# A change to a kernel

A Trainium2 kernel in raw Bass. Each change is traced through the code before it is run; then its result is given, and at the end why.

## The inputs

From the reference program:

~~~python
kernel_name = 'mk_adaln_d1_jaxref_r8_c24b73'
~~~

The reference program's inputs, by name, type and shape:

~~~text
L0_attn_x: float32 [4, 512, 256]
L0_attn_wq: float32 [256, 256]
L0_attn_wk: float32 [256, 256]
L0_attn_wv: float32 [256, 256]
L0_attn_wo: float32 [256, 256]
L0_ffn_gate_w: float32 [32, 256]
L0_ffn_gate_up_proj: float32 [32, 192, 256]
L0_ffn_down_proj: float32 [32, 256, 96]
L0_ffn_shared_gate_w: float32 [512, 256]
L0_ffn_shared_up_w: float32 [512, 256]
L0_ffn_shared_down_w: float32 [256, 512]
L0_ffn_shared_expert_gate_w: float32 [1, 256]
L0_c: float32 [4, 256]
L0_wmod: float32 [256, 1536]
~~~

## The kernel

This version passes the check below. Parts that the changes do not touch are left out, as marked.

~~~python
from contextlib import ExitStack
import concourse.bass as bass
from concourse import mybir
ALU = mybir.AluOpType
ACT = mybir.ActivationFunctionType
AXX = mybir.AxisListType.X
F32 = mybir.dt.float32
F32R = mybir.dt.float32r
I32 = mybir.dt.int32
U32 = mybir.dt.uint32
P = 128
B, S, D = 4, 512, 256
H, HD = 16, 16
KD = D // P
TJ = S // P
NT = B * TJ
G = 4
NG = H // G
E, TOPK, DM, DS = 32, 4, 96, 512
CAP = P + B * S
MT = B * S * TOPK // P + E
ROW = D + 2
SKIP = 1 << 20
NY = B * S * TOPK
EPS = 1e-5
XP = 8
# ... lines 27 to 33 stand in the diff
    def did(self, ins):
        ins.then_inc(self.sem, 1)
        self.n += 1
    def wait(self):
        self.eng.wait_ge(self.sem, self.n)
    def then(self, ins):
        self.did(ins)
        self.wait()
# ... lines 42 to 49 stand in the diff
            "WEIGHTS": 25, "RANKED": 26, "SLOTS": 27, "ENDED": 28}
    WHEN_LAST = {"NORM": (10, 10, 11, 11), "TOP": 16, "EXPERTS": 16, "SHIFT": 16, "EXPS": 17, "ONE": 17, "CHOICE": 17, "BEFORE": 18,
                 "WEIGHTS": 19, "RANKED": 20, "SLOTS": 20, "ENDED": 21}
    def __init__(self, b, kinds, used):
        self.b, self.kinds = b, kinds
        self.att, self.pre, self.post, self.mod, self.fill = (kind in kinds for kind in ("att", "pre", "post", "mod", "fill"))
        self.next = "next" in kinds
        self.uses, self.places = {}, {}
        if b < 0:
            for n, name in enumerate(self.LEAD):
                self.take(name, n % 2, used)
        elif self.att:
            half = 0
            for name, place in (self.FIRST if self.mod else self.LAST if self.fill else self.MIDDLE).items():
                if self.next or not name.startswith("NT"):
# ... lines 65 to 69 left out
    def at(self, name, place):
        return name in self.places and self.places[name][-1] == place
# ... lines 72 to 75 left out
        if place not in places:
# ... lines 77 to 83 left out
class Finish(Turn):
    CHAIN = {1: ("WO0", "WO1"), 6: ("HT0", "HT1"), 7: ("LOG",), 10: ("RANK", "CNT"), 15: ("TAB",)}
# ... lines 86 to 100 left out
class Late(Turn):
    BANKS = (4, 5, 0, 1)
    def __init__(self, b, used):
        super().__init__(b, {"late"}, used)
        s = B - 1
        self.shared = [f"SD0@{s - 1}", f"SD1@{s - 1}", f"SU0@{s}", f"SU1@{s}", f"SG2@{s}", f"SU2@{s}", f"SG3@{s}", f"SU3@{s}", f"SD0@{s}", f"SD1@{s}"]
        for n, name in enumerate(self.shared):
            self.take(name, self.BANKS[n % 4], used)
def adaln_moe_kernel(nc, x_in, wq, wk, wv, wo, gate, up, down, sgate, sup, sdown, c_in, wmod_in, out):
    ctx = ExitStack()
    with ctx:
        def sb(name, shape, dt=F32):
            return ctx.enter_context(nc.sbuf_tensor(name, shape, dt))
        def sem(name):
            return ctx.enter_context(nc.semaphore(name))
# ... lines 116 to 124 left out
        q_rows, k_rows, probs, v_ext, h2_even, mod_rows, up_sb, down_sb, comb = overlay(
# ... lines 126 to 128 left out
            [("comb", [P, NT, TOPK * D], F32)])
# ... lines 130 to 136 left out
        xn, y_sb = overlay([("xn", [P, TJ, D], F32)], [("y_sb", [P, 2 * YP, D], F32)])
        o_norm, e_hid, e_hidT = overlay(
            [("o_norm", [P, S // 32, 32], F32)], [("e_hid", [P, 2, 2 * DM], F32), ("e_hidT", [DM, 2, 2 * P], F32)])
        hT, o_rows, neg_max, h2T, xe, e_silu = overlay(
            [("hT", [P, KD, S], F32), ("o_rows", [P, S // 32, 32], F32), ("neg_max", [TJ * G, P], F32), ("h2T", [P, B - 1, KD, S], F32)],
            [("xe", [P, 2 * XP, ROW], F32), ("e_silu", [P, 2, 2 * DM], F32)])
# ... lines 143 to 145 left out
        x = sb("x", [P, NT * D])
        wq_sb, wk_sb, wv_sb = (sb(n, [P, KD, D]) for n in ("wq_sb", "wk_sb", "wv_sb"))
        wo_g = sb("wo_g", [P, B * KD * D])
        mod_b = sb("mod_b", [P, B * 3 * D])
# ... lines 150 to 159 left out
        bn = sb("bn", [P, NT, 6])
        mv = sb("mv", [P, NT, 2])
        rstd = sb("rstd", [P, NT])
        nmr = sb("nmr", [P, NT])
# ... lines 164 to 166 left out
        veps = sb("veps", [P, NT])
        mhalf = sb("mhalf", [P, NT])
# ... lines 169 to 172 left out
        thr_i, thr_f = sb("thr_i", [P, NT], I32), sb("thr_f", [P, NT])
        tile_i, tile_f = sb("tile_i", [P, 1], I32), sb("tile_f", [P, 1])
        home = sb("home", [P, NT * TOPK], I32)
        tails = sb("tails", [P, NT, TOPK, 2])
        dest = sb("dest", [P, 2 * XP], I32)
# ... lines 178 to 182 left out
        sg = sb("sg", [P, NT])
        before = sb("before", [P, TJ + 1, E])
# ... lines 185 to 189 left out
        ps = ctx.enter_context(nc.psum_tensor("ps", [P, 8, 512], F32))
# ... lines 191 to 193 left out
        mod_ld, qkv_ld, w_ld, sh_ld = (sem(n) for n in ("mod_ld", "qkv_ld", "w_ld", "sh_ld"))
        up_ld = [sem(f"up_ld{i}") for i in range(2)]
        x_ld = [sem(f"x_ld{i}") for i in range(B)]
        pool_s, dve_s, consts = sem("pool_s"), sem("dve_s"), sem("consts")
        c_exp, c_ready, stats, rstd_s, nmr_s, modT_ps, modT_s = (
            sem(n) for n in ("c_exp", "c_ready", "stats", "rstd_s", "nmr_s", "modT_ps", "modT_s"))
        mod_rows_s, modd_s, mod_b_ld, wo_g_s, modT2_s = (sem(n) for n in ("mod_rows_s", "modd_s", "mod_b_ld", "wo_g_s", "modT2_s"))
        xn_ready = sem("xn_ready")
        misc_full = [sem(f"misc{m}_full") for m in range(6)]
        misc_free = [sem(f"misc{m}_free") for m in range(6)]
        q_clear, ones_ld = sem("q_clear"), sem("ones_ld")
        rows_ld = [sem(f"rows_ld{g}") for g in range(NG)]
        sc_full, max_done, maxrow = sem("sc_full"), sem("max_done"), sem("maxrow")
        st_full, exp_done, pv_done, o_free, oT_s = (sem(n) for n in ("st_full", "exp_done", "pv_done", "o_free", "oT_s"))
        stats2, pow_s, rstd2_s, tanh_s = sem("stats2"), sem("pow_s"), sem("rstd2_s"), sem("tanh_s")
        rows_done, ex_in, ex_out, chosen_s, slots_s = (
            sem(n) for n in ("rows_done", "ex_in", "ex_out", "chosen_s", "slots_s"))
        h2_norm, weights_s = (sem(n) for n in ("h2_norm", "weights_s"))
        disp = [sem(f"disp{j}") for j in range(TJ)]
        tcol_s, tab_s, pad_s = sem("tcol_s"), sem("tab_s"), sem("pad_s")
        xe_ld = [sem(f"xe_ld{i}") for i in range(XP)]
        t_full, t_done, u_full, esilu_s, hid_s, ht_full, ht_done, y_full, y_done = (
# ... lines 216 to 222 stand in the diff
        lead = Turn(-1, {"pre"}, used)
        turns = [Turn(0, {"att", "pre", "mod", "next"}, used)]
        for b in range(1, B):
            turns.append(Turn(b, {"att", "post", "fill"} if b == B - 1 else {"att", "pre", "post"} if b == B - 2 else
                              {"att", "pre", "post", "next"}, used))
        fin = Finish(B, used)
        turn_of = dict(zip(range(-1, B + 1), [lead, *turns, fin]))
        all_uses = list(used)
        late = Late(B + 1, used)
        PAIRS = MT // 2
        WO_G_AT = (18, 20, 22, 26)
        ONE = P // G - 1
        def apart(eng):
            eng.sem_inc(passed, 1)
        def full(eng, t, name):
            m, n = t.use(name)
            eng.wait_ge(misc_full[m], n + 1)
            return ps[:, MISC[m], :]
        def frees(ins, t, name):
            ins.then_inc(misc_free[t.use(name)[0]], 1)
        def written(eng, t, name):
            m, n = t.use(name)
            eng.wait_ge(misc_free[m], n + 1)
# ... lines 246 to 248 left out
        def shared_turn(name):
            return fin if name in fin.uses else late
# ... lines 251 to 260 left out
        def _(sp):
            sp.dma_start(cT[:, :].rearrange("p (k b) -> p k b", k=KD), c_in.rearrange("(k p) b -> p k b", p=P)).then_inc(mod_ld, 16)
            sp.dma_start(wmod[:, :, 0:2 * D], wmod_in[:, 0:2 * D].rearrange("(k p) n -> p k n", p=P)).then_inc(mod_ld, 16)
            for w_d, w_s in ((wq, wq_sb), (wk, wk_sb), (wv, wv_sb)):
                sp.dma_start(w_s[:, :, :], w_d.rearrange("(k p) n -> p k n", p=P)).then_inc(qkv_ld, 16)
            def place_rows(t, c, g):
                n = t.b + 1
                m, u = t.use(f"QK{c}")
                sp.wait_ge(misc_free[m], u + 1)
                above(sp, st_full, 64 * (n - 2) + 16 * g + 16 if n >= 2 else 0)
                rows = (q_rows, k_rows)[c % 2]
                for i in range(G):
                    at = 32 * i + HD * (g % 2)
                    sp.dma_start(rows[32 * i:32 * i + HD, n % 2, g, :], qk_raw[at:at + HD, c, :]).then_inc(rows_ld[g], 16)
            def max_rows(t, g):
                m, n = t.use(f"MAX{g}")
                sp.wait_ge(misc_free[m], n + 1)
                for qt in range(TJ):
                    sp.dma_start(q_rows[ONE:P:P // G, (t.b + (g + 1) // NG) % 2, (g + 1) % NG, qt * P:(qt + 1) * P],
                                 neg_max[G * qt:G * qt + G, :]).then_inc(maxrow, 16)
            def modulation_out():
                sp.wait_ge(mod_rows_s, 2)
                sp.dma_start(modd[:, :, :], mod_rows[:, :, :]).then_inc(modd_s, 16)
                sp.wait_ge(modd_s, 16)
                sp.dma_start(gate_b[:, :, :], modd[:, 0, :].partition_broadcast(P)).then_inc(mod_b_ld, 16)
                sp.dma_start(mod_b[:, :].rearrange("p (b n) -> p b n", b=B),
                             modd[:, 1:4, :].rearrange("b f d -> b (f d)").partition_broadcast(P)).then_inc(mod_b_ld, 16)
            def pad(first, last):
                for e in range(first, last):
                    sp.dma_start(xs[e * CAP:e * CAP + P, :], pad_rows[:, :]).then_inc(pad_s, 16)
            def turn(t):
                max_rows(t, 0)
                if t.pre:
# ... lines 294 to 301 left out
                elif t.pre:
                    place_rows(t, 1, 0)
                    place_rows(t, 1, 1)
                if t.pre:
                    pad(11 * t.b, 11 * t.b + 11)
                max_rows(t, 2)
                if t.pre:
# ... lines 309 to 312 left out
            sp.wait_ge(consts, 3)
            sp.wait_ge(q_clear, 1)
            sp.dma_start(k_rows[ONE:P:P // G, :, :, :].rearrange("p w g n -> p (w g n)"),
# ... lines 316 to 319 left out
            sp.dma_start(wmod[:, :, 2 * D:6 * D], wmod_in[:, 2 * D:6 * D].rearrange("(k p) n -> p k n", p=P)).then_inc(w_ld, 16)
            for w_d, w_s in ((wo, wo_sb), (gate, gate_sb)):
                sp.dma_start(w_s[:, :, :], w_d.rearrange("(k p) n -> p k n", p=P)).then_inc(w_ld, 16)
            max_rows(lead, 3)
            for w_d, w_s in ((sgate, sgate_sb), (sup, sup_sb), (sdown, sdown_sb)):
                sp.dma_start(w_s[:, :, :], w_d.rearrange("(k p) n -> p k n", p=P)).then_inc(sh_ld, 16)
# ... lines 326 to 328 left out
            def paced():
                above(sp, up_ld[parts % 2], 16 * (parts // 2))
            sp.wait_ge(pv_done, 4 * NG * B)
            n = E * 2 * DM // WP
            for k in range(KD):
                for w in range(WP):
                    paced()
                    sp.dma_start(up_sb[:, k * E * 2 * DM + w * n:k * E * 2 * DM + w * n + n],
                                 up[k * P:(k + 1) * P, w * n:w * n + n]).then_inc(up_ld[parts % 2], 16)
                    parts += 1
            for j in range(TJ):
                sp.wait_ge(disp[j], 16 * TOPK * (B - 1))
            n = E // 4 * D
            for w in range(4):
                paced()
                sp.dma_start(down_sb[:, w * n:w * n + n], down[:, w * n:w * n + n]).then_inc(up_ld[parts % 2], 16)
                parts += 1
            sp.wait_ge(pad_s, 16 * (E + 1))
# ... lines 347 to 353 stand in the diff
                    sp.dma_start(xe[:, 2 * r + half, :], xs[bass.ds(at, P), :]).then_inc(xe_ld[r], 16)
            for r in range(XP):
                load_pair(r, r)
            with sp.Fori(1, PAIRS // XP, 1) as i:
                for r in range(XP):
                    sp.wait_ge(y_out[r % YP], 32 * (XP // YP * (i - 1) + r // YP + 1))
                    apart(sp)
                    load_pair(XP * i + r, r)
            for r in range(YP):
                sp.wait_ge(y_out[r], 32 * (PAIRS // YP))
            for t in range(NT):
                sp.dma_start(comb[:, t, :], yk[t * P * TOPK:(t + 1) * P * TOPK, :].rearrange(
                    "(p k) d -> p (k d)", k=TOPK)).then_inc(comb_ld[t], 16)
        @block.gpsimd
        def _(pool):
# ... lines 369 to 374 left out
            st.did(pool.iota(thr_i[:, :], pattern=[[P, NT]], base=0, channel_multiplier=0))
            st.did(pool.iota(tile_i[:, :], pattern=[[0, 1]], base=0, channel_multiplier=1))
            st.did(pool.iota(home[:, :], pattern=[[P * TOPK, NT], [1, TOPK]], base=0, channel_multiplier=TOPK))
# ... lines 378 to 387 left out
            pool.sem_inc(consts, 1)
            def deviations(lo, hi, turn):
                pool.wait_ge(stats, turn)
                st.then(pool.tensor_scalar(veps[:, lo:hi], mv[:, lo:hi, 1], EPS, None, ALU.add))
# ... lines 392 to 396 left out
            deviations(TJ, NT, 2)
# ... lines 398 to 401 left out
            def scale_and_shift(t):
# ... lines 403 to 407 left out
                for half in range(2):
                    two = h2[p % 2][:, 2 * half:2 * half + 2, 0:D]
                    st.then(pool.tensor_tensor(two, two, mod_b[:, (3 * p + 1) * D:(3 * p + 2) * D].unsqueeze(1).to_broadcast([P, 2, D]), ALU.mult))
                    st.did(pool.tensor_tensor(two, two, mod_b[:, 3 * p * D:(3 * p + 1) * D].unsqueeze(1).to_broadcast([P, 2, D]), ALU.add))
            def dispatch(t):
# ... lines 413 to 415 left out
                for k in range(TOPK):
                    for j in range(TJ):
                        if k:
                            pool.wait_ge(disp[j], 64 * p + 16 * k)
                        st.then(pool.tensor_copy(h2[p % 2][:, j, D:D + 2], tails[:, bass.ds(TJ * p + j, 1), k, :]))
                        pool.indirect_dma_start(out=xs, out_offset=bass.IndirectOffsetOnAxis(
                            ap=slot_i[:, TOPK * j + k:TOPK * j + k + 1], axis=0), in_=h2[p % 2][:, j, :], in_offset=None).then_inc(disp[j], 16)
                    if k == 2 and t is turns[B - 1]:
                        deviations2(fin)
# ... lines 425 to 428 left out
                scale_and_shift(t)
                dispatch(t)
            scale_and_shift(fin)
            dispatch(fin)
            with pool.Fori(0, PAIRS // XP, 1) as i:
                for r in range(XP):
                    pool.wait_ge(y_done, XP * i + r + 1)
                    apart(pool)
                    for half in range(2):
                        n = 2 * r + half
# ... lines 439 to 450 stand in the diff
                act.dma_start(x[:, b * TJ * D:(b + 1) * TJ * D].rearrange("p (j d) -> p j d", d=D),
                              x_in[b].rearrange("(j p) d -> p j d", p=P)).then_inc(x_ld[b], 16)
            load_x(0)
            act.wait_ge(mod_ld, 32)
            act.activation(ctmp[:, :], cT[:, :], ACT.Exp, scale=-1.0).then_inc(c_exp, 1)
            for b in range(1, B):
                load_x(b)
            def normalise(t, js=range(TJ)):
                n = t.b + 1
                for j in js:
                    act.activation(xn[:, j, :], x[:, bass.ds((TJ * n + j) * D, D)], ACT.Identity,
                                   scale=rstd[:, bass.ds(TJ * n + j, 1)], bias=nmr[:, bass.ds(TJ * n + j, 1)]).then_inc(xn_ready, 1)
            def to_hT(t, name, n):
                k = int(name[2])
                frees(act.activation(hT[:, k, :], full(act, t, name), ACT.Identity,
                                     scale=modT[:, bass.ds((2 + k) * B + n, 1)], bias=modT[:, bass.ds(k * B + n, 1)]), t, name)
# ... lines 467 to 480 left out
            def negate_max(t, g):
                src = full(act, t, f"MAX{g}")
                above(act, maxrow, 64 * (NG * t.b + g + 1))
                frees(act.activation(neg_max[:, :], src[0:TJ * G, 0:P], ACT.Copy, scale=-1.0), t, f"MAX{g}")
            def copy_out(t, name, to, part=None):
                src = full(act, t, name)
                frees(act.activation(to, src if part is None else part(src), ACT.Copy), t, name)
            def second_norm(t, js):
# ... lines 489 to 493 left out
                for j in js:
                    act.activation(h2[p % 2][:, j, 0:D], x[:, bass.ds((TJ * p + j) * D, D)], ACT.Identity,
                                   scale=rstd2[:, j:j + 1], bias=nmr2[:, j:j + 1]).then_inc(h2_norm, 1)
            def h2T_out(t, k):
# ... lines 498 to 501 left out
                frees(act.activation(h2_columns(s, k), src, ACT.Identity, scale=modT2[:, bass.ds((2 + k) * B + s, 1)],
                                     bias=modT2[:, bass.ds(k * B + s, 1)]), t, f"HT{k}")
            def tanh_gate(s, c):
                name = f"SG{c}@{s}"
                t = shared_turn(name)
                src = full(act, t, name)
                k = 4 * s + c
                if k >= 2:
                    two = f"SU{(k - 2) % 4}@{(k - 2) // 4}"
                    written(act, shared_turn(two), two)
                act.activation(sh_tanh[:, c % 2, :], src, ACT.Tanh, scale=0.5).then_inc(tanh_s, 1)
            def expert_weights(t):
                act.wait_ge(ex_in, 2 * t.b)
                act.activation(ex[:, :, :], ex[:, :, :], ACT.Exp).then_inc(ex_out, 1)
                act.activation(sgt[:, :], lg[:, :, E], ACT.Exp, scale=-1.0).then_inc(ex_out, 1)
            def logits_out(t):
# ... lines 518 to 525 stand in the diff
                    if t.at(f"NT{k}", place):
                        to_hT(t, f"NT{k}", t.b + 2)
                    if t.at(f"V{k}", place):
                        values_out(t, k)
                    if t.at(f"HT{k}", place):
                        h2T_out(t, k)
# ... lines 532 to 537 stand in the diff
                    norms = t.WHEN_LAST["NORM"] if t.fill else t.WHEN["NORM"]
                    if place in norms:
                        second_norm(t, [j for j in range(TJ) if norms[j] == place])
                    if t.at("LOG", place):
                        logits_out(t)
                    if t.now("EXPS", place):
                        expert_weights(t)
            def turn(t):
                for g in range(NG):
                    for u in range(16):
# ... lines 548 to 550 left out
                        act.activation(probs[:, u % 8, :], ps[:, st_bank(t.b, g, u), :], ACT.Exp).then_inc(exp_done, 1)
# ... lines 552 to 574 left out
            negate_max(lead, 3)
# ... lines 576 to 579 left out
            finish(fin)
            def silu(q, r):
                act.wait_ge(u_full, q + 1)
                above(act, hid_s, q - 1)
                act.activation(e_silu[:, r % 2, :].rearrange("p (h n) -> p h n", h=2),
                               ps[:, 2 + r % 2, 0:4 * DM].rearrange("p (h n) -> p h n", h=2)[:, :, 0:DM], ACT.Silu).then_inc(esilu_s, 1)
            def result_out(q, r, i=0):
                act.wait_ge(y_full, q + 1)
                above(act, y_out[r % YP], 32 * (XP // YP * i + r // YP))
                y_at = 2 * (r % YP)
                act.activation(y_sb[:, y_at:y_at + 2, :].rearrange("p h d -> p (h d)"), ps[:, 6 + r % 2, :],
                               ACT.Copy).then_inc(y_done, 1)
            def hidden_out(q, r):
                act.wait_ge(ht_full, q + 1)
                above(act, y_full, q - 1)
                act.activation(e_hidT[:, r % 2, :], ps[0:DM, 4 + r % 2, 0:2 * P], ACT.Copy).then_inc(ht_done, 1)
# ... lines 596 to 602 left out
            for r in range(XP):
                slot(0, r, r, r)
            with act.Fori(1, PAIRS // XP, 1) as i:
                for r in range(XP):
                    slot(i, XP * i + r, r, XP)
            for r in range(3):
                slot(PAIRS // XP, PAIRS + r, r, XP, r)
            for c in (2, 3):
                tanh_gate(B - 1, c)
            for t in range(NT):
                act.wait_ge(x3_done, t + 1)
                b, j = divmod(t, TJ)
                act.dma_start(out[b, j * P:(j + 1) * P, :], x[:, t * D:(t + 1) * D]).then_inc(stored, 16)
            act.wait_ge(stored, 16 * NT)
        @block.tensor
        def _(pe):
            pe.wait_ge(mod_ld, 32)
            pe.wait_ge(c_ready, 1)
            for c in range(2 * KD):
                for k in range(KD):
                    mm = pe.matmul(ps[:, 0, c * B:(c + 1) * B], wmod[:, k, c * P:(c + 1) * P], cT[:, k * B:(k + 1) * B],
# ... lines 624 to 626 left out
            def claim(t, name):
                m, n = t.use(name)
                above(pe, misc_free[m], n)
                return ps[:, MISC[m], :]
# ... lines 631 to 637 left out
            def project_qk(t, c, halves=(0, 1)):
                if c == 0:
                    for k in range(KD):
                        if t.b < 1:
                            written(pe, t, f"TP{k}")
                        else:
                            written(pe, turn_of[t.b - 1], f"NT{k}")
# ... lines 645 to 658 left out
            def score(b, g, n, banks=SC):
# ... lines 660 to 664 left out
                pe.matmul(ps[:, banks[u % len(banks)], :], q_rows[32 * i:32 * i + ONE, b % 2, g, qt * P:(qt + 1) * P],
                          k_rows[32 * i:32 * i + ONE, b % 2, g, :], start=True, stop=True, tile_position=(32 * i, 0)).then_inc(sc_full, 1)
            def turn_max(t, g):
                pe.wait_ge(max_done, 64 * t.b + 16 * g + 32)
                bank = claim(t, f"MAX{g}")
                filled(pe.transpose(bank[0:TJ * G, 0:P], max_q[:, (g + 1) % 2, :, :].rearrange("p q i -> p (q i)"), ident[:, :]), t, f"MAX{g}")
            def scoreT(b, g, n):
# ... lines 672 to 682 left out
                else:
                    if b == 0 and u == 2:
                        written(pe, lead, "V1")
                    above(pe, exp_done, 64 * b + u - 2)
                pe.matmul(ps[:, st_bank(b, g, n), :], k_rows[32 * i:32 * i + 32, b % 2, g, kt * P:(kt + 1) * P],
                          q_rows[32 * i:32 * i + 32, b % 2, g, :], start=True, stop=True, tile_position=(32 * i, 0)).then_inc(st_full, 1)
            def values(b, g, kt):
                pe.wait_ge(exp_done, 64 * b + 16 * g + 4 * kt + 4)
                if kt == 0:
                    above(pe, o_free, NG * b + g)
                    for m in range(2):
                        written(pe, turn_of[b - 1], f"V{m}")
                for i in range(G):
                    mm = pe.matmul(ps[32 * i:32 * i + 32, O, :], v_ext[:, b % 2, kt, head(g, i), :], probs[:, (4 * kt + i) % 8, :],
# ... lines 697 to 717 left out
            def modulation_columns(t):
                bank = claim(t, "MODT")
# ... lines 720 to 723 left out
                filled(mm, t, "MODT")
            def logits(t):
                written(pe, t, "HT0")
                written(pe, t, "HT1")
# ... lines 728 to 746 left out
            def shared(name):
                t = shared_turn(name)
                s, c = int(name[4]), int(name[2])
                if name[1] == "D":
                    if c == 0:
                        written(pe, shared_turn(f"SU3@{s}"), f"SU3@{s}")
# ... lines 753 to 757 left out
                else:
                    bank = claim(t, name)
                    w = sgate_sb if name[1] == "G" else sup_sb
                    for k in range(KD):
                        mm = pe.matmul(bank, w[:, k, c * P:(c + 1) * P], h2_columns(s, k), start=(k == 0), stop=(k == KD - 1))
                filled(mm, t, name)
            def between(t, place):
                g = place // 8
                if place % 2 == 0:
                    if place % 8:
# ... lines 768 to 775 stand in the diff
                    if t.at(f"NT{k}", place):
                        tokens_to_columns(t, f"NT{k}", t.b + 2)
                    if t.halves(f"V{k}", place):
                        project_v(t, k, t.halves(f"V{k}", place))
                    if t.at(f"MOD{k}", place):
                        modulate(t, k)
                    if t.at(f"WO{k}", place):
                        project_o(t, k)
                    if t.at(f"HT{k}", place):
                        pe.wait_ge(h2_norm, TJ * t.b)
                        rows_to_columns(t, f"HT{k}", h2[(t.b - 1) % 2], k)
# ... lines 787 to 792 stand in the diff
                    logits(t)
                if t.at("RANK", place):
                    ranks(t)
            def tokens_to_columns(t, name, n):
                pe.wait_ge(xn_ready, TJ * n + TJ)
                rows_to_columns(t, name, xn, int(name[2]))
            def turn(t):
                for g in range(NG):
                    step = 2 if g < 2 or t.pre else 4
                    for u in range(0, 16, step):
# ... lines 803 to 839 left out
            turn_max(lead, 3)
# ... lines 841 to 848 left out
            finish(fin)
# ... lines 850 to 857 left out
            def turn_rows(i, q, r):
                pe.wait_ge(xe_ld[r], 32 * i + 32)
                above(pe, t_done, q - 1)
                for half in range(2):
                    for k in range(KD):
                        mm = pe.transpose(ps[:, r % 2, (2 * half + k) * P:(2 * half + k + 1) * P],
                                          xe[:, 2 * r + half, k * P:(k + 1) * P], ident[:, :])
                mm.then_inc(t_full, 1)
            def widen(q, r, es):
# ... lines 867 to 871 left out
                for half in range(2):
                    for k in range(KD):
                        mm = pe.matmul(ps[:, 2 + r % 2, 2 * DM * half:2 * DM * (half + 1)],
# ... lines 875 to 878 left out
            def turn_hidden(q, r):
                pe.wait_ge(hid_s, q + 1)
                above(pe, ht_done, q - 1)
                for half in range(2):
                    mm = pe.transpose(ps[0:DM, 4 + r % 2, half * P:(half + 1) * P],
                                      e_hid[:, r % 2, half * DM:(half + 1) * DM], ident[:, :])
                mm.then_inc(ht_full, 1)
            def narrow(q, r, es):
                pe.wait_ge(ht_done, q + 1)
                above(pe, y_done, q - 1)
                for half in range(2):
                    mm = pe.matmul(ps[:, 6 + r % 2, half * D:(half + 1) * D], e_hidT[:, r % 2, half * P:(half + 1) * P],
                                   down_sb[:, bass.ds(es[half] * D, D)], start=True, stop=True)
                mm.then_inc(y_full, 1)
            def slots(i, rs, begun, more):
                es = {}
                def known(r):
                    w = r // 2
                    if w not in es:
                        es[w] = experts(XP // 2 * i + w)
                    return es[w][2 * (r % 2):2 * (r % 2) + 2]
                for r in rs:
                    q = XP * i + r
                    old = r if begun is None else begun
# ... lines 903 to 912 left out
            slots(0, range(XP), None, True)
            with pe.Fori(1, PAIRS // XP, 1) as i:
                slots(i, range(XP), XP, True)
            slots(PAIRS // XP, range(3), XP, False)
            pe.wait_ge(hid_s, PAIRS)
            for name in late.shared[0:2]:
                shared(name)
            pe.wait_ge(y_done, PAIRS)
            for name in late.shared[2:8]:
                shared(name)
            pe.wait_ge(t_done, PAIRS)
            for c in range(2):
                shared(f"SD{c}@{B - 1}")
# ... lines 926 to 932 stand in the diff
        @block.vector
        def _(dve):
            st = Steps(dve, dve_s)
            def statistics(lo, hi):
                for t in range(lo, hi):
                    if t % TJ == 0:
                        dve.wait_ge(x_ld[t // TJ], 16)
                    st.did(dve.bn_stats(bn[:, t, :], x[:, t * D:(t + 1) * D]))
                st.wait()
                for t in range(lo, hi):
                    ins = dve.bn_aggr(mv[:, t, :], bn[:, t, :])
                ins.then_inc(stats, 1)
            def minus_mean_over_deviation(lo, hi, turn):
                dve.wait_ge(rstd_s, turn)
                dve.scalar_tensor_tensor(out=nmr[:, lo:hi], in0=mv[:, lo:hi, 0], scalar=-1.0, in1=rstd[:, lo:hi],
                                         op0=ALU.mult, op1=ALU.mult).then_inc(nmr_s, 1)
# ... lines 949 to 951 left out
            st.then(dve.tensor_scalar(ctmp[:, :], ctmp[:, :], 1.0, None, ALU.add))
            st.then(dve.reciprocal(ctmp[:, :], ctmp[:, :]))
            dve.tensor_tensor(cT[:, :], cT[:, :], ctmp[:, :], ALU.mult).then_inc(c_ready, 1)
            minus_mean_over_deviation(0, TJ, 1)
            dve.wait_ge(modT_ps, 1)
            st.then(dve.tensor_copy(modT[:, 0:KD * B], ps[:, 0, 0:KD * B]))
            dve.tensor_scalar(modT[:, KD * B:], ps[:, 0, KD * B:2 * KD * B], 1.0, None, ALU.add).then_inc(modT_s, 1)
            def score_max(b, g, n, banks=SC):
                qt, i = n // G, (n + 2) % G
                dve.wait_ge(sc_full, 64 * b + 16 * g + n + 1)
                dve.tensor_reduce(max_q[:, g % 2, qt, i:i + 1], ps[:, banks[(16 * g + n) % len(banks)], :], AXX, ALU.max).then_inc(max_done, 1)
            def heads_turned(b, g):
                st.wait()
                dve.wait_ge(pv_done, 16 * b + 4 * g + 4)
                dve.transpose(o_rows[:, :, :].rearrange("p q d -> p (q d)"), ps[:, O, :]).then_inc(o_free, 1)
            def heads_normalised(b, g):
                dve.wait_ge(o_free, NG * b + g + 1)
                st.then(dve.reciprocal(rsum[:, :], o_rows[:, :, HD]))
                st.did(dve.tensor_tensor(o_norm[:, :, HD * (g % 2):HD * (g % 2) + HD], o_rows[:, :, 0:HD],
                                         rsum[:, :].unsqueeze(2).to_broadcast([P, S // 32, HD]), ALU.mult))
# ... lines 972 to 974 left out
            def guarded_gate(to, src):
                sign, size = gtmp[0:B, 0, :], gtmp[0:B, 1, :]
                st.then(dve.tensor_scalar(sign, src, 0.0, 2.0, ALU.is_ge, ALU.mult))
                st.then(dve.tensor_scalar(sign, sign, -1.0, None, ALU.add))
                st.then(dve.tensor_tensor(size, src, sign, ALU.mult))
                st.did(dve.scalar_tensor_tensor(out=to, in0=size, scalar=0.25, in1=sign, op0=ALU.max, op1=ALU.mult))
            def modulation(t, s):
# ... lines 982 to 984 left out
                if s == 0:
# ... lines 986 to 988 left out
                    written(dve, t, "MOD0")
                else:
                    guarded_gate(mod_rows[:, 3, :], bank[0:B, D:2 * D])
                    frees(dve.tensor_scalar(mod_rows[:, 2, :], bank[0:B, 0:D], 1.0, None, ALU.add), t, "MOD1")
                    st.wait()
                    written(dve, t, "MOD1")
                dve.sem_inc(mod_rows_s, 1)
            def gated_wo(b):
                dve.wait_ge(mod_b_ld, 32)
                for k in range(KD):
                    ins = dve.tensor_tensor(wo_g[:, (b * KD + k) * D:(b * KD + k + 1) * D], wo_sb[:, k, :], gate_b[:, b, :], ALU.mult)
                if b == B - 1:
                    ins.then_inc(wo_g_s, 1)
            def modulation_columns(t):
                bank = full(dve, t, "MODT")
                st.then(dve.tensor_copy(modT2[:, 0:KD * B], bank[:, 0:KD * B]))
                frees(dve.tensor_scalar(modT2[:, KD * B:], bank[:, KD * B:2 * KD * B], 1.0, None, ALU.add), t, "MODT")
                written(dve, t, "MODT")
                dve.sem_inc(modT2_s, 1)
            def residual(t, m):
                bank = full(dve, t, f"WO{m}")
                two = x[:, bass.ds((t.b - 1) * (TJ * D) + 2 * m * D, 2 * D)]
                frees(dve.tensor_tensor(two, bank, two, ALU.add), t, f"WO{m}")
            def statistics2(t, m):
                p = t.b - 1
                written(dve, t, f"WO{m}")
                for j in (2 * m, 2 * m + 1):
                    st.did(dve.bn_stats(bn[:, j, :], x[:, bass.ds((TJ * p + j) * D, D)]))
            def variances2(t):
# ... lines 1018 to 1021 left out
                dve.tensor_scalar(veps[:, 0:TJ], mv2[:, :, 1], EPS, None, ALU.add).then_inc(stats2, 1)
            def minus_mean2(t):
                dve.wait_ge(pow_s, t.b)
                dve.scalar_tensor_tensor(out=nmr2[:, :], in0=mv2[:, :, 0], scalar=-1.0, in1=rstd2[:, :],
                                         op0=ALU.mult, op1=ALU.mult).then_inc(rstd2_s, 1)
            def top_logits(t):
                written(dve, t, "LOG")
# ... lines 1029 to 1039 left out
            def choices_of_one(t):
                st.wait()
                st.then(dve.tensor_copy(e4[:, :, :], i8[:, :, 0:TOPK]))
                st.then(dve.tensor_tensor(onehot[:, :, :], iota_ef[:, :].unsqueeze(1).to_broadcast([P, TJ * TOPK, E]),
                                          e4[:, :, :].rearrange("p j k -> p (j k)").unsqueeze(2).to_broadcast([P, TJ * TOPK, E]),
                                          ALU.is_equal))
            def choices(t):
                st.did(dve.tensor_copy(before[:, 0, :], before[:, TJ, :]))
                st.did(dve.tensor_reduce(chosen[:, :, :], onehot[:, :, :].rearrange("p (j k) e -> p j e k", k=TOPK), AXX, ALU.add))
            def counts_before(t):
                st.wait()
                for j in range(TJ - 1):
                    st.then(dve.tensor_tensor(before[:, j + 1, :], before[:, j, :], chosen[:, j, :], ALU.add))
                dve.tensor_tensor(before[:, TJ, :], before[:, TJ - 1, :], chosen[:, TJ - 1, :], ALU.add).then_inc(chosen_s, 1)
            def weights(t):
                p = t.b - 1
                dve.wait_ge(ex_out, 2 * t.b)
                st.then(dve.tensor_reduce(z4[:, :], ex[:, :, 0:E], AXX, ALU.add))
                st.then(dve.reciprocal(z4[:, :], z4[:, :]))
                st.then(dve.tensor_tensor(p4[:, :, :], ex[:, :, E:E + TOPK], z4[:, :].unsqueeze(2).to_broadcast([P, TJ, TOPK]), ALU.mult))
                st.then(dve.tensor_reduce(s4[:, :], p4[:, :, :], AXX, ALU.add))
            def weights_end(t):
                p = t.b - 1
                st.then(dve.tensor_scalar(s4[:, :], s4[:, :], 1e-20, None, ALU.add))
                st.then(dve.reciprocal(s4[:, :], s4[:, :]))
                st.did(dve.tensor_tensor(tails[:, bass.ds(p * TJ, TJ), :, 1], p4[:, :, :], s4[:, :].unsqueeze(2).to_broadcast([P, TJ, TOPK]), ALU.mult))
                st.then(dve.tensor_scalar(sgt[:, :], sgt[:, :], 2.0, 2.0, ALU.mult, ALU.add))
                dve.reciprocal(sg[:, bass.ds(p * TJ, TJ)], sgt[:, :]).then_inc(weights_s, 1)
            def ranks_out(t):
                bank = full(dve, t, "RANK")
                frees(dve.tensor_tensor(rank[:, :, :], bank[:, 0:TJ * E].rearrange("p (j e) -> p j e", e=E),
                                        base_f[:, :].unsqueeze(1).to_broadcast([P, TJ, E]), ALU.add), t, "RANK")
            def slots(t):
                written(dve, t, "RANK")
                st.did(dve.tensor_tensor(picked[:, :, :].rearrange("p (j k) e -> p j k e", k=TOPK),
                                          onehot[:, :, :].rearrange("p (j k) e -> p j k e", k=TOPK),
                                          rank[:, :, :].unsqueeze(2).to_broadcast([P, TJ, TOPK, E]), ALU.mult))
            def slots_out(t):
                st.wait()
                st.then(dve.tensor_reduce(slot_f[:, :], picked[:, :, :], AXX, ALU.add))
# ... lines 1080 to 1084 left out
            def tile_table(t):
                frees(dve.tensor_copy(cnt[:, :], full(dve, t, "CNT")[:, 0:E]), t, "CNT")
                written(dve, t, "CNT")
                over = gtmp[:, :, :].rearrange("p a e -> p (a e)").rearrange("p (e r) -> p e r", r=NT)
                st.then(dve.tensor_tensor(over, cnt[:, :].unsqueeze(2).to_broadcast([P, E, NT]),
                                          thr_f[:, :].unsqueeze(1).to_broadcast([P, E, NT]), ALU.is_gt))
                st.then(dve.tensor_reduce(ntile[:, :], over, AXX, ALU.add))
                st.then(dve.tensor_tensor_scan(ctile[:, :], ones[:, 0:E], ntile[:, :], 0.0, ALU.mult, ALU.add))
                st.then(dve.tensor_scalar(past[:, :], ctile[:, :], tile_f[:, 0:1], None, ALU.is_le))
                st.did(dve.tensor_reduce(tcol[:, 0:1], past[:, :], AXX, ALU.add))
                st.then(dve.tensor_tensor(past_n[:, :], past[:, :], ntile[:, :], ALU.mult))
                st.then(dve.tensor_reduce(tcol[:, 1:2], past_n[:, :], AXX, ALU.add))
                cur = past_n
                st.did(dve.tensor_scalar(cur[:, 0:1], past[:, 0:1], -1.0, 1.0, ALU.mult, ALU.add))
                st.then(dve.tensor_tensor(cur[:, 1:E], past[:, 0:E - 1], past[:, 1:E], ALU.subtract))
                st.then(dve.tensor_tensor(cur[:, :], cur[:, :], cnt[:, :], ALU.mult))
                st.did(dve.tensor_reduce(tcol[:, 4:5], cur[:, :], AXX, ALU.add))
                st.did(dve.tensor_tensor(tcol[:, 2:3], tile_f[:, :], tcol[:, 1:2], ALU.subtract))
                st.did(dve.tensor_scalar(tcol[:, 3:4], past[:, E - 1:E], float(P), float(-P), ALU.mult, ALU.add))
                st.then(dve.tensor_scalar(tcol2[:, 0:1], tcol[:, 0:1], float(E - 1), None, ALU.min))
                st.then(dve.scalar_tensor_tensor(out=tcol[:, 5:6], in0=tcol[:, 2:3], scalar=tcol[:, 3:4], in1=tcol[:, 4:5],
                                                 op0=ALU.mult, op1=ALU.add))
                dve.scalar_tensor_tensor(out=tcol2[:, 1:2], in0=tcol[:, 0:1], scalar=float(CAP), in1=tcol[:, 5:6],
                                         op0=ALU.mult, op1=ALU.add).then_inc(tcol_s, 1)
            def pack_table(t):
                frees(dve.tensor_copy(tabf[:, :], full(dve, t, "TAB")[0:1, 0:2 * P]), t, "TAB")
                written(dve, t, "TAB")
                four = tabf[:, 0:P].rearrange("o (w n) -> o w n", n=4)
                for n in (2, 1, 0):
                    st.then(dve.scalar_tensor_tensor(out=four[:, :, 3], in0=four[:, :, 3], scalar=32.0, in1=four[:, :, n],
                                                     op0=ALU.mult, op1=ALU.add))
                dve.tensor_copy(tab[:, 0:P // 4], four[:, :, 3])
                dve.tensor_copy(tab[:, P:2 * P], tabf[:, P:2 * P]).then_inc(tab_s, 1)
            def shared(name):
# ... lines 1119 to 1121 left out
                if name[1] == "G":
                    dve.wait_ge(tanh_s, 4 * s + c + 1)
                    frees(dve.scalar_tensor_tensor(out=sh_tanh[:, c % 2, :], in0=sh_tanh[:, c % 2, :], scalar=1.0, in1=bank,
                                                   op0=ALU.add, op1=ALU.mult), t, name)
                elif name[1] == "U":
                    gate_of = f"SG{c}@{s}"
                    written(dve, shared_turn(gate_of), gate_of)
# ... lines 1129 to 1131 left out
                    frees(dve.tensor_tensor(sh_hidT[:, c, :], sh_tanh[:, c % 2, :], bank, ALU.mult), t, name)
                else:
                    for j in (2 * c, 2 * c + 1):
                        ins = dve.scalar_tensor_tensor(out=gtmp[:, j % 2, :], in0=bank[:, (j % 2) * D:(j % 2 + 1) * D],
                                                       scalar=sg[:, TJ * s + j:TJ * s + j + 1],
                                                       in1=mod_b[:, (3 * s + 2) * D:(3 * s + 3) * D], op0=ALU.mult, op1=ALU.mult)
                        if j % 2:
                            frees(ins, t, name)
                        else:
                            st.did(ins)
                    st.wait()
# ... lines 1143 to 1150 stand in the diff
                if place == 1 and t.post:
                    heads_normalised(t.b - 1, 3)
                if place == 2 and t.post:
                    heads_back(1)
                if place in (8, 16, 24):
                    heads_turned(t.b, place // 8 - 1)
                if place in (9, 17):
                    heads_normalised(t.b, place // 8 - 1)
                if place == 29:
                    heads_back(0)
                if place == 30:
                    heads_normalised(t.b, 2)
                if t.mod:
                    for m in range(2):
                        if t.at(f"MOD{m}", place):
                            modulation(t, m)
                    if t.at("MODT", place):
# ... lines 1168 to 1170 left out
                if t.post:
                    for m in range(2):
                        if t.at(f"WO{m}", place):
                            residual(t, m)
                        if t.at(f"WO{m}", place - 1):
# ... lines 1176 to 1201 left out
            def turn(t):
                for g in range(NG):
                    for u in range(16):
                        if g < 2:
                            score_max(t.b, g + 2, u)
                        elif t.pre:
# ... lines 1208 to 1241 left out
            statistics(TJ, NT)
# ... lines 1243 to 1248 left out
            minus_mean_over_deviation(TJ, NT, 2)
# ... lines 1250 to 1253 left out
            finish(fin)
            def columns_out(q, r):
                dve.wait_ge(t_full, q + 1)
                above(dve, u_full, q - 1)
                dve.tensor_copy(xeT[:, r % 2, :], ps[:, r % 2, :]).then_inc(t_done, 1)
            def gated(q, r):
# ... lines 1260 to 1262 left out
                for half in range(2):
                    ins = dve.scalar_tensor_tensor(
                        out=e_hid[:, r % 2, half * DM:(half + 1) * DM], in0=ps[:, 2 + r % 2, (2 * half + 1) * DM:(2 * half + 2) * DM],
                        scalar=xe[:, 2 * (r % XP) + half, D + 1:D + 2], in1=e_silu[:, r % 2, half * DM:(half + 1) * DM],
                        op0=ALU.mult, op1=ALU.mult)
                ins.then_inc(hid_s, 1)
            for r in range(XP):
                columns_out(r, r)
                if r:
                    gated(r - 1, r - 1)
            with dve.Fori(1, PAIRS // XP, 1) as i:
                for r in range(XP):
# ... lines 1275 to 1299 stand in the diff
    from concourse import mybir as _mybir
    from concourse.bass_utils import run_bass_kernel_spmd as _run
    i = {k[3:]: _np.asarray(v) for k, v in inputs.items()}
    arrays = {
        "x": i["attn_x"],
        "wq": i["attn_wq"].T, "wk": i["attn_wk"].T, "wv": i["attn_wv"].T, "wo": i["attn_wo"].T,
        "gate": _np.concatenate([i["ffn_gate_w"], i["ffn_shared_expert_gate_w"]], axis=0).T,
        "up": i["ffn_gate_up_proj"].transpose(2, 0, 1).reshape(D, E * 2 * DM),
        "down": i["ffn_down_proj"].transpose(2, 0, 1).reshape(DM, E * D),
        "sgate": i["ffn_shared_gate_w"].T, "sup": i["ffn_shared_up_w"].T, "sdown": i["ffn_shared_down_w"].T,
# ... lines 1310 to 1318 left out
~~~

## The check

Each version is built for the chip and then run in the instruction-level simulator with its race detector on. The run must end, and the outputs must be finite and agree with the reference within bounds. A version can fail by a data race, a semaphore race, a deadlock, NaN or inf, wrong values, a read of memory that it has not written, or a refusal by the build. The simulator fills memory that was never written with NaN and refuses most reads of bytes that still belong to an earlier tile. The race detector takes semaphore waits and drains, with what follows from them, as order. Queue order serves between TensorE's matmuls and transposes, except in the row-tile case below; on another engine it does not order a compute instruction's write after an earlier compute instruction's read, whatever the distance. It also counts as data races, when nothing orders them, two engines on one PSUM bank and 32-partition quadrant, reads included; two matmuls from different row tiles of one tiling mode into one bank and quadrant; and two Pool instructions in which different Q7 cores both read or both write the same 16 partitions, the cores being counted from each operand's start partition. A wait on an engine's compute instruction covers its earlier compute instructions. Most reads of SBUF or PSUM bytes last written under another tensor's name are refused, padding included.

## Change 1, to the kernel above

~~~diff
--- before.py
+++ after.py
@@ -27,7 +27,7 @@
 YP = 4
 CR = 8
 WP = 6
-BY_PE = (8, 10, 12, 14)
+BY_PE = (4, 6, 8, 10, 12, 14)
 class Steps:
     def __init__(self, eng, sem):
         self.eng, self.sem, self.n = eng, sem, 0
@@ -42,8 +42,8 @@
 class Turn:
     LEAD = ("TP0", "TP1", "QK0", "QK1", "QK2", "QK3", "V0", "V1", "MAX3")
     FIRST = {"MAX0": 0, "TP0": 1, "TP1": 3, "QK0": 5, "QK1": 7, "MAX1": 8, "MOD0": 9, "MOD1": 11, "V0": (13, 15),
-             "MAX2": 16, "MODT": 17, "QK2": (19, 21), "QK3": 23, "MAX3": 24, "V1": (27, 29), "NT0": 30, "NT1": 31}
-    MIDDLE = {"MAX0": 0, "QK0": 1, "WO0": 3, "WO1": 5, "MAX1": 8, "QK1": 9, "V0": (11, 13), "HT0": 14, "HT1": 15,
+             "MAX2": 16, "MODT": 17, "QK2": (19, 21), "QK3": (23, 25), "MAX3": 26, "V1": (27, 29), "NT0": 30, "NT1": 31}
+    MIDDLE = {"MAX0": 0, "QK0": 1, "WO0": 3, "WO1": 5, "QK1": (7, 9), "MAX1": 10, "V0": (11, 13), "HT0": 14, "HT1": 15,
               "MAX2": 16, "LOG": 17, "QK2": (19, 21), "QK3": 23, "MAX3": 24, "RANK": 25, "V1": (27, 29), "NT0": 30, "NT1": 31}
     LAST = {"MAX0": 0, "WO0": 3, "WO1": 5, "MAX1": 8, "HT0": 12, "HT1": 13, "LOG": 15, "MAX2": 16, "RANK": 20}
     WHEN = {"NORM": (10, 11, 12, 13), "TOP": 18, "EXPERTS": 19, "SHIFT": 20, "EXPS": 21, "ONE": 21, "CHOICE": 22, "BEFORE": 23,
@@ -216,7 +216,7 @@
             sem(n) for n in ("t_full", "t_done", "u_full", "esilu_s", "hid_s", "ht_full", "ht_done", "y_full", "y_done"))
         y_out = [sem(f"y_out{i}") for i in range(YP)]
         comb_ld = [sem(f"comb_ld{i}") for i in range(NT)]
-        sum_full, prod_s, x3_done, stored, late_s = (sem(n) for n in ("sum_full", "prod_s", "x3_done", "stored", "late_s"))
+        sum_full, prod_s, x3_done, stored = (sem(n) for n in ("sum_full", "prod_s", "x3_done", "stored"))
         passed = sem("passed")
         SC, ST, O, MISC = (0, 1, 2), (3, 4, 7), 5, (6, 7, 0, 1, 2, 3)
         used = [0] * len(MISC)
@@ -347,7 +347,7 @@
             sp.wait_ge(tab_s, 1)
             for j in range(TJ):
                 sp.wait_ge(disp[j], 16 * B * TOPK)
-            written(sp, fin, f"SU3@{B - 2}")
+            written(sp, fin, f"SU3@{B - 3}")
             def load_pair(q, r):
                 for half in range(2):
                     at = sp.value_load(tab[0:1, bass.ds(P + 2 * q + half, 1)], min_val=0, max_val=E * CAP)
@@ -439,12 +439,6 @@
                         pool.indirect_dma_start(out=yk, out_offset=bass.IndirectOffsetOnAxis(
                             ap=dest[:, n:n + 1], axis=0), in_=y_sb[:, n % (2 * YP), :], in_offset=None,
                             bounds_check=NY - 1, oob_is_err=False).then_inc(y_out[r % YP], 16)
-            for t in range(NT):
-                if t == NT - TJ:
-                    pool.wait_ge(late_s, 2)
-                pool.wait_ge(prod_s, t + 1)
-                pool.tensor_tensor(x[:, t * D:(t + 1) * D], x[:, t * D:(t + 1) * D], y_sb[:, t % CR, :], ALU.add).then_inc(x3_done, 1)
-                pool.wait_ge(x3_done, t + 1)
         @block.scalar
         def _(act):
             def load_x(b):
@@ -518,8 +512,9 @@
                 copy_out(t, "LOG", lg[:, :, :],
                          lambda s: s[:, 0:TJ * 64].rearrange("p (j e) -> p j e", j=TJ)[:, :, 0:E + 1])
             def between(t, place):
-                if t.att and place % 8 == 0 and (place < 24 or t.pre):
-                    negate_max(t, place // 8)
+                for g in (0, 2):
+                    if t.at(f"MAX{g}", place):
+                        negate_max(t, g)
                 for k in range(KD):
                     if t.at(f"TP{k}", place):
                         to_hT(t, f"TP{k}", t.b + 1)
@@ -532,6 +527,9 @@
                 for c in range(4):
                     if t.at(f"QK{c}", place):
                         raw_qk(t, c)
+                for g in (1, 3):
+                    if t.at(f"MAX{g}", place):
+                        negate_max(t, g)
                 if t.next and place in (18, 20, 22, 26):
                     normalise(turn_of[t.b + 1], [(18, 20, 22, 26).index(place)])
                 if t.post:
@@ -768,8 +766,9 @@
                         values(t.b, g, place // 2 % 4 - 1)
                     elif g or t.post:
                         values(t.b if g else t.b - 1, (g - 1) % NG, TJ - 1)
-                if place % 8 == 0 and (g < 3 or t.pre):
-                    turn_max(t, g)
+                for m in (0, 2):
+                    if t.at(f"MAX{m}", place):
+                        turn_max(t, m)
                 for k in range(KD):
                     if t.at(f"TP{k}", place):
                         tokens_to_columns(t, f"TP{k}", t.b + 1)
@@ -787,6 +786,9 @@
                 for c in range(4):
                     if t.halves(f"QK{c}", place):
                         project_qk(t, c, t.halves(f"QK{c}", place))
+                for m in (1, 3):
+                    if t.at(f"MAX{m}", place):
+                        turn_max(t, m)
                 if t.at("MODT", place):
                     modulation_columns(t)
                 if t.at("LOG", place):
@@ -926,7 +928,7 @@
             for n, t in enumerate(BY_PE):
                 pe.wait_ge(comb_ld[t], 16)
                 if n >= 2:
-                    pe.wait_ge(prod_s, BY_PE[n - 2] + 1)
+                    pe.wait_ge(prod_s, n - 1)
                 for k in range(TOPK):
                     mm = pe.matmul(ps[:, n % 2, 0:D], ident[:, :], comb[:, t, k * D:(k + 1) * D], start=(k == 0), stop=(k == TOPK - 1))
                 mm.then_inc(sum_full, 1)
@@ -1143,8 +1145,6 @@
                     written(dve, t, name)
                     two = x[:, (TJ * s + 2 * c) * D:(TJ * s + 2 * c + 2) * D]
                     st.then(dve.tensor_tensor(two, two, gtmp[:, :, :].rearrange("p j d -> p (j d)"), ALU.add))
-                    if t is late and s == B - 1:
-                        dve.sem_inc(late_s, 1)
             def between(t, place):
                 if place == 0 and t.post:
                     heads_turned(t.b - 1, 3)
@@ -1275,25 +1275,25 @@
                     columns_out(XP * i + r, r)
                     gated(XP * i + r - 1, (r - 1) % XP)
             gated(PAIRS - 1, XP - 1)
-            def gated_sum(t, total):
-                b = t // TJ
-                if t >= CR:
-                    dve.wait_ge(x3_done, t - CR + 1)
-                dve.tensor_tensor(y_sb[:, t % CR, :], total, mod_b[:, (3 * b + 2) * D:(3 * b + 3) * D], ALU.mult).then_inc(prod_s, 1)
             cuts = {0: (0, 6), 1: (6, 8), 4: (8, 9), 6: (9, 10)}
             for t in range(NT):
                 for name in late.shared[slice(*cuts.get(t, (0, 0)))]:
                     shared(name)
+                four = comb[:, t, :]
+                one = four[:, 0:D]
+                scale = mod_b[:, (3 * (t // TJ) + 2) * D:(3 * (t // TJ) + 3) * D]
                 if t in BY_PE:
                     n = BY_PE.index(t)
                     dve.wait_ge(sum_full, n + 1)
-                    gated_sum(t, ps[:, n % 2, 0:D])
+                    dve.tensor_tensor(one, ps[:, n % 2, 0:D], scale, ALU.mult).then_inc(prod_s, 1)
+                    dve.wait_ge(prod_s, n + 1)
                 else:
-                    four = comb[:, t, :]
                     dve.wait_ge(comb_ld[t], 16)
                     st.then(dve.tensor_tensor(four[:, 0:2 * D], four[:, 0:2 * D], four[:, 2 * D:4 * D], ALU.add))
-                    st.then(dve.tensor_tensor(four[:, 0:D], four[:, 0:D], four[:, D:2 * D], ALU.add))
-                    gated_sum(t, four[:, 0:D])
+                    st.then(dve.tensor_tensor(one, one, four[:, D:2 * D], ALU.add))
+                    st.then(dve.tensor_tensor(one, one, scale, ALU.mult))
+                rows = x[:, t * D:(t + 1) * D]
+                dve.tensor_tensor(rows, rows, one, ALU.add).then_inc(x3_done, 1)
 def kernel(**inputs):
     import numpy as _np
     import concourse.bacc as _bacc
~~~

### Trace

1. The hunks, in order.
- `BY_PE` grows to (4, 6, 8, 10, 12, 14): PE writes `ps[:, n % 2, 0:D]` (banks 0, 1) for n = 0..5.
- `FIRST`: QK3 at (23, 25), MAX3 at 26. `MIDDLE`: QK1 at (7, 9), MAX1 at 10. In `MIDDLE` the order of `take` changes, so use counts change.
- `late_s` is removed.
- SP waits for `SU3@{B - 3}` instead of `SU3@{B - 2}` before `load_pair` writes `xe`.
- The Pool tail (`x += y_sb`, `x3_done`) is removed.
- ACT and PE: `negate_max` and `turn_max` follow `t.at`; g = 1, 3 come after QK in the same place.
- PE waits `prod_s >= n - 1`.
- The DVE increment of `late_s` is removed.
- The DVE tail writes `one = comb[:, t, 0:D]` and adds it into `x` itself.

2. `prod_s`. Only BY_PE tiles increment it now, so it reaches n + 1 after tile n. PE at n = 2 waits for 1, the DVE read of bank 0 for n = 0. At n = 5 it waits for 4, the read of bank 1 for n = 3. DVE's own `wait_ge(prod_s, n + 1)` orders the write of `one` before the add into `x`. DVE overwrites `comb[:, t, 0:D]`, which PE reads; `dve.wait_ge(sum_full, n + 1)` sits on the last matmul of the group and closes that.

3. Banks of the late names. `BANKS = (4, 5, 0, 1)` index `MISC = (6, 7, 0, 1, 2, 3)`, giving PSUM banks 2, 3, 6, 7. So the late names never touch banks 0 and 1, and tiles 4 and 6 do not collide with `SD0@3` (bank 2) or `SD1@3` (bank 3). PE's first write to banks 0 and 1 follows `pe.wait_ge(t_done, PAIRS)`, which covers the last `columns_out` read.

4. Can the tail deadlock? PE issues `SD0@3` and `SD1@3` before the BY_PE sums. `SD0@3` needs `SU3@3` freed and bank 2's previous use, shared[4] = `SG2@3`, freed; `SD1@3` needs shared[5] freed. DVE handles shared[0:6] at t = 0 and [6:8] at t = 1. At t = 4 DVE runs `SD0@3`, then waits `sum_full >= 1`; PE has all it needs. At t = 6 it runs `SD1@3`, then waits for 2. No cycle forms.

5. `x` in the tail. `shared("SD…")` updates `x` under `st.then`, so it completes before later DVE work. `SD@2` updates tiles 8..11 at t = 0, `SD@3` tiles 12..15 at t = 4 and 6, all before those tiles are added; this replaces `late_s`. ACT stores tile t after `x3_done >= t + 1`, now incremented by DVE alone, in order. The final add of tile t is not awaited on DVE, but later DVE work touches other tiles of `x` and `comb`. The removed Pool block held waits only for its own adds; `y_sb` is no longer written in the tail. All operands are DVE-legal, with one PSUM input.

6. The reordered places. Order in `MIDDLE` becomes MAX0, QK0, WO0, WO1, QK1, MAX1, V0. QK1 holds its bank from 7 to 9 and nothing else is taken in between, since MAX1 moved from 8 to 10. In `FIRST`, QK3 spans 23 to 25 and MAX3 follows at 26. Dictionary order equals place order in both. `turn_max(t, 1)` at 10 waits `max_done >= 64b + 48`, reached earlier than before. It reads `max_q[:, 0]`, holding group 2, computed during g = 0. The next write of `max_q[:, 0]` is the next batch's group 0, during g = 2, places 16 onward, after place 10.

7. MAX3 at 26 in `FIRST`. `turn_max(t, 3)` reads `max_q[:, 0]`, the next batch's group 0, written in g = 2. During g = 3 DVE writes the next group 1 into `max_q[:, 1]`. The next write of half 0 falls in the next turn's g = 0. No overlap. `scoreT` for the dependent group waits on lines that are left out; two places of delay remain well ahead of place 16 and of the next turn.

8. SP order against the new places. In `turn`, SP issues `max_rows(t, 0)`, left-out lines, then `place_rows(t, 1, 0)`, `place_rows(t, 1, 1)` under `elif t.pre`, then `pad` and `max_rows(t, 2)`. Where `max_rows(t, 1)` stands is left out. If it stands before `place_rows(t, 1, ·)`, SP waits for MAX1's release (place 10) before moving QK1 out of `qk_raw[:, 1]`. ACT's `negate_max(t, 1)` waits `maxrow >= 64·(4b + 2)`, which `max_rows(t, 0)` supplies earlier. No printed wait makes MAX1 depend on `place_rows` of QK1, so either order runs. The same holds for QK3 and MAX3.

9. `LAST`: MAX0, MAX1, MAX2 at 0, 8, 16, no MAX3; `t.at` returns false for the absent name, matching the old `place < 24 or t.pre`. The lead's MAX3 is still called directly.

10. The SP wait. The write in question: `sp.dma_start(xe[:, 2 * r + half, :], xs[...])`. `xe` is [P, 16, 258] floats, 16512 bytes, overlaid on `hT` (4096 bytes), `o_rows` (2048), `neg_max` (512) and `h2T` (3·2·512·4 = 12288). Laid end to end, `h2T` spans 6656..18944: slot 0 to 10752, slot 1 to 14848, slot 2 to 18944. `xe` covers 0..16512 and reaches into slot 2; `e_silu` (1536 bytes) follows to 18048. The body of `overlay` and `h2_columns` are left out; by size alone, `xe` plus `e_silu` cover 18048 of 18944 bytes.

11. Who reads slot 2 last? The late list starts at `SD0@2`, so `SG0..3@2` and `SU0..3@2` belong to `fin`, and PE reads `h2_columns(2, k)` in each. `h2T` has B − 1 = 3 slots for s = 0..2 at the least (`h2_even` may take some batches; that mapping is left out). The old wait on `SU3@2` freed by DVE covered the PE's last read for s = 2. The new wait on `SU3@1` covers only reads through s = 1.

12. Do SP's other waits cover the s = 2 reads? `tab_s >= 1` follows `pack_table`, which follows TAB at chain step 15 of `fin`, hence PE work issued before TAB. `disp[j] >= 16·B·TOPK` follows Pool's `dispatch(fin)`, which follows the slots after RANK at step 10. The old line existed as a separate wait, and the shared names for s = 0, 1, 2 all sit in `fin` (`written(sp, fin, "SU3@1")` resolves there), 28 names against a chain ending at 15. Their placing is left out. With that count the s = 2 names most plausibly come after TAB, and no printed wait ties `tab_s` or `disp` to `SU3@2`. Then `load_pair` for r = 7, rows 14 and 15 at bytes 14448..16512, writes bytes PE may still read, and the `xe_ld` waits come only after.

13. Forecast. Steps 2 to 9 close on printed lines. The one weakened guard is step 10 to 12: the `xe` DMAs lose their only printed order after PE's reads of batch 2's columns. It is harmless only if batch 2's columns lie outside `xe`, as in `h2_even` or a slot order that keeps them clear, or if those names precede TAB; those lines are left out. On the printed sizes `xe` reaches every `h2T` slot, so a data race between the `xe` load and the shared-expert matmuls is the likeliest first failure, with a pass as the close alternative.

Verdict before the run: it fails with a data race (chance of passing: 46 in 100).

### Result

The version failed with a data race.

~~~text
RaceCondition: Single-core race (core 0)
WRITE(xe) without proper synchronization with prior op READ(h2T) which is PE instruction #1086, but this WRITE is only synchronized with PE instructions through #1055. The current op is SDMA packets on HWDGE queue of SP (qSPDynamicHW) engines 0,1,2,3,4,5,6,7,8,9,10,11,12,13,14,15 (#270 on engine 0).
Prior Instruction I-4573 :  PE Matmult wait:S[misc5_free]>=6 out=[dt.float32@ps_set+1536:[[4096, 128], [1, 512]]] in=[dt.float32@h2T_set+2048:[[3072, 128], [1, 512]], dt.float32@sup_sb_set+384:[[1024, 128], [1, 128]]] start_tensor_calc=True stop_tensor_calc=False tile_size=(128, 128) tile_position=(0, 0) 
Current Instruction I-611 :  SP DMACopy out=[dt.float32@xe_set+3612:[[4128, 128], [1, 258]], R64[SP_bcreg0_lo:SP_bcreg0_hi]] in=[dt.float32@dispatched_set:R[SP_tmp_609][[258, 128], [1, 258]], R64[SP_bcreg0_lo:SP_bcreg0_hi]] queue=qSPDynamicHW mode=Copy oob_is_err=True cce_op=AluOpType.bypass single_packet=False ant_dge_precooked=True  update:S[xe_ld7]+=16
~~~

## Trying a fix

Steps 10 to 12 found it: `READ(h2T)` is `SU3@2`'s matmul (`sup_sb_set+384` is c = 3, `h2T_set+2048` slot 2); `xe_set+3612` is row 14, r = 7. SP's wait on `SU3@{B - 3}` set it off; `SU3@{B - 2}` must be freed first.

~~~diff
--- before.py
+++ after.py
@@ -348,5 +348,5 @@
             for j in range(TJ):
                 sp.wait_ge(disp[j], 16 * B * TOPK)
-            written(sp, fin, f"SU3@{B - 3}")
+            written(sp, fin, f"SU3@{B - 2}")
             def load_pair(q, r):
                 for half in range(2):
~~~

DVE frees `SU3@2` only after reading PE's finished product, so SP's wait covers the matmul at `h2T_set+2048` and PE's earlier reads of slot 2. The name belongs to `fin`, ahead of the expert loop, so no cycle should form. The main risk is a fault hidden in the tail, which the stopped run had not reached; its `prod_s` and `x3_done` counts, banks and `comb` reuse hold on printed lines. Chance of passing: 90 in 100.

The patched version passed the check.

The run confirms that the patched version passes; it was not run on a chip. The patch cures the fault but adds more order than needed: the wait holds all 16 loads, and laid end to end only rows 14 and 15 reach slot 2. It gives up the change's earlier start of the others. Reading the matmul as `SU3@2`'s rested on the left-out `h2_columns`. The patch restores the old line, so its run tests the other hunks together without that one; no run tested any of them singly.

## Why change 1 failed

The rule, from the check: a DMA write is ordered after another engine's read only by a wait or drain, with what follows from them, covering that read. Before the change, `written(sp, fin, f"SU3@{B - 2}")` gave it.

The Trainium skill, "Trainium Architecture — The Big Picture", says engines synchronize only through semaphores. On a chip the load could overwrite batch 2's columns before PE reads them, depending on timing (not run).

The trace in hindsight. Steps 10 to 12 decided it. Step 10's byte ranges and step 11's account of the weakened wait hold, and step 12 named the right load. Step 12 slips where it says that the shared names for s = 0, 1, 2 all sit in `fin`: `SD0@2` and `SD1@2` stand in the late list. Its count of 28 leaves them out, so the slip did not bear on the result. Step 6 slips in one clause as well: no hunk makes `max_done` reach 64b + 48 earlier; the wait for it only comes later, at place 10 instead of 8 in `MIDDLE`.

Steps 10 and 11 left `overlay` and `h2_columns` open, and step 12 guessed that batch 2's names follow TAB. The message settles that the load meets slot 2 and that SP's waits, `tab_s` and `disp` among them, do not cover the read. That the slot holds batch 2 remains likely, borne out by the wait on `SU3@2`. Steps 7 and 8 rested on left-out lines too; the patched version keeps the hunks they trace and passes. The trace named no second fault, and the run showed none.

To carry over. When a wait ahead of a DMA into an overlaid buffer is moved to an earlier event, compute the byte range of each destination row against the old tensor's slots. Each load must be ordered, by waits or drains and what follows from them, after other engines' last reads of every slot it reaches.
